# A change to a kernel

A Trainium2 kernel in raw Bass. Each change is traced through the code before it is run; then its result is given, and at the end why.

## The inputs

From the reference program:

~~~python
kernel_name = 'mk_xattn_ffn_d1_seqx_r8_88a702'
~~~

The reference program's inputs, by name, type and shape:

~~~text
x: float32 [1, 1024, 128]
ctx_1024: float32 [1, 6404, 128]
L0_xattn_Wq: float32 [128, 128]
L0_xattn_bq: float32 [128]
L0_xattn_Wk: float32 [128, 128]
L0_xattn_bk: float32 [128]
L0_xattn_Wv: float32 [128, 128]
L0_xattn_bv: float32 [128]
L0_xattn_Wo: float32 [128, 128]
L0_xattn_bo: float32 [128]
L0_ffn_ln1_w: float32 [128]
L0_ffn_ln1_b: float32 [128]
L0_ffn_ln2_w: float32 [128]
L0_ffn_ln2_b: float32 [128]
L0_ffn_Wqkv: float32 [128, 384]
L0_ffn_bqkv: float32 [384]
L0_ffn_Wo: float32 [128, 128]
L0_ffn_bo: float32 [128]
L0_ffn_gate_W: float32 [128, 8]
L0_ffn_fc1_w: float32 [8, 512, 128]
L0_ffn_fc1_b: float32 [8, 512]
L0_ffn_fc2_w: float32 [8, 128, 512]
L0_ffn_fc2_b: float32 [8, 128]
~~~

## The kernel

This version passes the check below. Parts that the changes do not touch are left out, as marked.

~~~python
from contextlib import ExitStack
import numpy as np
import concourse.bass as bass
from concourse import mybir
F32 = mybir.dt.float32
BF16 = mybir.dt.bfloat16
U32 = mybir.dt.uint32
ALU = mybir.AluOpType
ACT = mybir.ActivationFunctionType
AX = mybir.AxisListType
P = 128
D = 128
H, HD = 16, 8
N = 1024
NB = N // P
SK = 6404
KT = SK // P
TAIL = SK - KT * P
SKP = KT * P + 32
HG = 4
NG = H // HG
QH = 512
NHALF = N // QH
UNITS = NG * NHALF
QB = QH // P
PARTS = 3
PROD = PARTS * PARTS * HD
ROWS1 = 96
ROWS2 = ROWS1 + PARTS
VC = HD + 1
STEP = 3
TURNS = (KT - 2) // STEP
MCH = TURNS + 1
MK = SK // MCH
MW = SK - (MCH - 1) * MK
CW = 512
CHUNKS = -(-SK // CW)
VG = -(-KT // 4)
E, F, FC = 8, 512, 4
SCALE = float(np.float32(1.0) / np.sqrt(np.float32(HD)))
EPS = 1e-5
TILES = 2 * HG
SPU = 1 + HG * KT
APU = 1 + KT
ORDER = ((0, "max", 1, 2, "max", "values", "max", 3),
         (0, "max", 1, 2, "max", "values", "max", 3),
         (0, "max", 1, 2, "max", "values", 3))
assert MW <= 512 and SPU % 3 == 0 and TURNS * STEP == KT - 2
def with_output(step):
    return 1 if 2 <= step < UNITS else 0
def first_use(step):
    n = 1
    for s in range(step):
        n += TILES * MCH + with_output(s) + (1 if s < UNITS - 1 else 0)
    return n
def loop_use(step):
    return first_use(step) + with_output(step) + TILES - 1
def maxima_use(step):
    return first_use(step + 1) - 1
def output_use(u):
    return first_use(u + 2) + 1 if u + 2 < UNITS else first_use(UNITS) + u + 2 - UNITS
def build(nc, A):
    ctx = ExitStack()
    with ctx:
        def sb(name, shape, dt=F32):
            return ctx.enter_context(nc.sbuf_tensor(name, shape, dt))
        def sem(name):
            return ctx.enter_context(nc.semaphore(name))
        ps = ctx.enter_context(nc.psum_tensor("ps", [P, 8, 512], F32))
        ACC = 7
        score_bank = lambda n: 4 + n % 3
        kparts = nc.dram_tensor("kparts", [PARTS, P, SKP], BF16, kind="Internal").ap()
        qparts = nc.dram_tensor("qparts", [PARTS, P, N], BF16, kind="Internal").ap()
        k2parts = nc.dram_tensor("k2parts", [PARTS, P, N], BF16, kind="Internal").ap()
        q2parts = nc.dram_tensor("q2parts", [PARTS, P, N], BF16, kind="Internal").ap()
        KS = sb("KS", [P, 2, HG * SKP], BF16)
        keys = [KS[:, p, :].rearrange("r (h n) -> r h n", h=HG) for p in range(2)]
        ctxT = KS[:, 1, 0:2 * SK].bitcast(F32)
# ... lines 79 to 85 left out
        QU = sb("QU", [P, 3, HG, QH], BF16)
        V = sb("V", [P, KT, H, VC])
        V2 = V[:, :, :, :].rearrange("k t h c -> k (t h c)")[:, 0:NB * H * VC].rearrange(
            "k (t h c) -> k t h c", t=NB, h=H)
        VTAIL = sb("VTAIL", [P, NG, P])
        VST = sb("VST", [P, STEP, HG, 32])
        PR = sb("PR", [P, STEP, HG, QH])
        PRf = PR[:, :, :, :].rearrange("k a h q -> k (a h q)")
        PTAIL = sb("PTAIL", [P, QH])
        OA = sb("OA", [P, QH])
        OX = sb("OX", [P, NB, D])
        X = sb("X", [P, NB, D])
        Z = sb("Z", [P, NB, D])
        NX = sb("NX", [P, NB, D])
        XT = sb("XT", [P, N])
        PM = sb("PM", [P, HG, QB, MCH])
        C32 = sb("C32", [P, HG, QB])
        C3 = sb("C3", [P, HG, QB, PARTS], BF16)
        RD = sb("RD", [P, QB, HG])
# ... lines 105 to 110 left out
        ident = sb("ident", [P, P])
# ... lines 112 to 116 left out
        wq, wk, wv, wo, wo2 = (sb(n, [P, D]) for n in ("wq", "wk", "wv", "wo", "wo2"))
# ... lines 118 to 157 left out
        S = {n: sem(n) for n in names}
        kstored = [S["kstored0"], S["kstored1"]]
        keys_in = [S["keys_in0"], S["keys_in1"]]
        qu_in = [S["qu_in0"], S["qu_in1"], S["qu_in2"]]
        cwidth = lambda c: min(CW, SK - c * CW)
        PLAN = [("k", 0), ("k", 1), ("k", 2), ("q", 0)]
        PLAN += [x for n in range(VG) for x in ([("k", n + 3)] if n + 3 < CHUNKS else []) + [("v", n)]]
        PLAN += [("vt", 0)]
        def kts2(half):
            return (half + 1) * QB
        def cols2(half, kt):
            return max(0, kt - half * QB) * P
        BASE1 = output_use(UNITS - 1) + 1
        TILES2 = HG * QB
        def base2(step):
            return BASE1 + (TILES2 + 1) * step + max(0, step - 1)
        SBASE2 = [SPU * UNITS]
        ABASE2 = [APU * UNITS]
        for u in range(UNITS):
# ... lines 177 to 181 left out
            def put(dst, src, s):
                sp.dma_start(dst, src).then_inc(s, 16)
# ... lines 184 to 207 left out
            def stage_queries(u):
                g, half = divmod(u, NHALF)
                src = qparts[:, :, half * QH:(half + 1) * QH].rearrange("j (h d) n -> j d h n", d=HD)
                for j in range(PARTS):
                    for i in range(PARTS):
                        r = (PARTS * j + i) * HD
                        put(QU[r:r + HD, u % 3, :, :], src[i, :, g * HG:(g + 1) * HG, :], qu_in[u % 3])
            def stage_keys(g):
                src = kparts.rearrange("j (h d) n -> j d h n", d=HD)
                for j in range(PARTS):
                    for i in range(PARTS):
                        r = (PARTS * j + i) * HD
                        put(keys[g % 2][r:r + HD, :, :], src[j, :, g * HG:(g + 1) * HG, :], keys_in[g % 2])
# ... lines 221 to 270 left out
        def _(pool):
# ... lines 272 to 275 left out
            for h in range(HG):
                pool.memset(VTAIL[32 * h:32 * h + TAIL, :, 32 * h + HD:32 * h + VC], 1.0).then_inc(S["ones_set"], 1)
            pool.wait_ge(S["ones_set"], 3 + HG)
            pool.wait_ge(S["v_out"], VG)
            def stage(u, kt, slot):
                if u or not (isinstance(kt, int) and kt < STEP):
                    pool.wait_ge(S["av_done"], APU * u + kt - 1)
                g = u // NHALF
                pool.tensor_copy(VST[:, slot, :, 0:VC], V[:, bass.ds(kt, 1), g * HG:(g + 1) * HG, :]
                                 .rearrange("k a h c -> k (a h) c")).then_inc(S["vst_ready"], 1)
# ... lines 286 to 294 left out
        def _(act):
            def ln_sqrt(n):
                act.wait_ge(S["ln_var"], n)
                act.activation(sd[:, :], ve[:, :], ACT.Sqrt).then_inc(S["ln_sqrt"], 1)
            act.wait_ge(S["wkv_in"], 32)
            ln_sqrt(1)
            for kind, c in PLAN:
# ... lines 302 to 314 left out
                if kind == "q":
# ... lines 316 to 319 left out
                    for half in range(NHALF):
                        q = slice(half * QH, (half + 1) * QH)
                        act.wait_ge(S["q_r1"], half + 1)
                        act.activation(q3[:, 1, q], qr[:, q], ACT.Copy).then_inc(S["q_p2"], 1)
            def exp_tile(n, dst, src):
                act.wait_ge(S["s_ready"], n + 1)
                act.activation(dst, src, ACT.Exp).then_inc(S["exp_done"], 1)
            def exp_keys(u, kt, slot):
                if u or not (isinstance(kt, int) and kt < STEP):
                    act.wait_ge(S["av_done"], APU * u + kt - 1)
                for h in range(HG):
                    n = h if isinstance(kt, int) and kt == 0 else 1 + HG * kt + h
                    exp_tile(SPU * u + n, PR[:, slot, h, :], ps[:, score_bank(h if n is h else 1 + HG * slot + h), :])
            def shift_rows(u, dst, bank):
                for h in (0, 1):
                    act.activation(dst[:, h, :], ps[32 * h:32 * h + PARTS, bank, :], ACT.Copy)\
                       .then_inc(S["shift_rows"], 1)
            for step in range(UNITS + 1):
                u = step - 1
                if u >= 0:
                    exp_keys(u, 0, 0)
                    if u:
                        act.wait_ge(S["av_done"], 1 + APU * u)
                    exp_tile(SPU * u + HG, PTAIL[:, :], ps[:, score_bank(HG), :])
                    exp_keys(u, 1, 1)
                    with act.Fori(0, TURNS) as i:
                        for j in range(STEP):
                            exp_keys(u, i * STEP + (j + 2), (j + 2) % STEP)
                if step < UNITS:
                    n = maxima_use(step)
                    act.wait_ge(S["p1_ready"], n + 1)
                    shift_rows(step, QU[ROWS1:ROWS2, step % 3, :, :], 2 * (n % 2))
                if u >= 0:
                    act.wait_ge(S["av_done"], 1 + APU * (u + 1))
                    if u:
                        act.wait_ge(S["p1_free"], output_use(u - 1) + 1 + 2)
                    act.activation(OA[:, :], ps[:, ACC, :], ACT.Copy).then_inc(S["acc_copied"], 1)
            act.wait_ge(S["ot_psum"], 2)
            act.activation(XT[:, QH:N], ps[:, 1, :], ACT.Copy).then_inc(S["ot_ready"], 1)
# ... lines 359 to 362 left out
            for t, f, r in (("q2", qf, qr), ("k2", k2f, k2r)):
                parts = q3 if t == "q2" else k23
                act.wait_ge(S[t + "_f32"], 1)
                act.activation(parts[:, 0, :], f, ACT.Copy).then_inc(S[t + "_p1"], 1)
                act.wait_ge(S[t + "_r1"], 1)
                act.activation(parts[:, 1, :], r, ACT.Copy).then_inc(S[t + "_p2"], 1)
            for step in range(UNITS + 1):
                u = step - 1
                if u >= 0:
                    half = u % NHALF
                    for kt in range(kts2(half)):
                        a = ABASE2[u] + kt
                        act.wait_ge(S["av_done"], a - STEP + 2)
                        if u == 0 and kt == 0:
                            act.wait_ge(S["k2_p3"], 1)
                            act.wait_ge(S["q2stored"], 16)
                        c0 = cols2(half, kt)
                        for h in range(HG):
                            n = SBASE2[u] + HG * kt + h
                            exp_tile(n, PR[:, a % STEP, h, c0:QH], ps[:, score_bank(n), c0:QH])
                    act.wait_ge(S["av_done"], 1 + ABASE2[u + 1])
                    act.wait_ge(S["p1_free"], (base2(u + 1) if u else BASE1) + 2)
                    act.activation(OA[:, :], ps[:, ACC, :], ACT.Copy).then_inc(S["acc_copied"], 1)
                if step < UNITS:
                    n = base2(step) + TILES2
                    g, half = divmod(step, NHALF)
                    act.wait_ge(S["p1_ready"], n + 1)
                    shift_rows(step, q2s[ROWS1:ROWS2, g * HG:(g + 1) * HG, half * QH:(half + 1) * QH], 2 * (n % 2))
            act.wait_ge(S["o2t_psum"], 2)
            act.activation(XT[:, QH:N], ps[:, 1, :], ACT.Copy).then_inc(S["o2t_ready"], 1)
# ... lines 393 to 409 left out
        def _(dve):
            chained = [0]
            def link(ins):
                chained[0] += 1
                ins.then_inc(S["chain"], 1)
                dve.wait_ge(S["chain"], chained[0])
# ... lines 416 to 435 left out
            def over_rows(dst, in0, row, op):
                return dve.tensor_tensor(dst, in0, row[:, None, :].to_broadcast([P, NB, D]), op)
# ... lines 438 to 440 left out
            for kind, c in PLAN:
# ... lines 442 to 478 left out
                if kind == "vt":
                    dve.wait_ge(S["av_done"], 1)
                    dve.wait_ge(S["ones_set"], 3 + HG)
                    for h in range(HG):
                        r = slice(32 * h, 32 * h + TAIL)
                        i = dve.tensor_tensor(
                            VTAIL[r, :, 32 * h:32 * h + HD],
                            ps[r, 2, 0:D].rearrange("p (g h d) -> p g h d", g=NG, d=HD)[:, :, h, :],
                            vb[r, :, :].rearrange("p (g h) d -> p g h d", g=NG)[:, :, h, :], ALU.add)
                        i.then_inc(S["p1_free"], 1) if h >= 2 else None
            def negated_maxima_parts(partial):
                if partial is not None:
                    link(dve.tensor_reduce(C32[:, :, :], partial, AX.X, ALU.max, negate=True))
                for part in range(PARTS - 1):
                    link(dve.tensor_copy(C3[:, :, :, part], C32[:, :, :]))
                    link(dve.tensor_tensor(C32[:, :, :], C32[:, :, :], C3[:, :, :, part], ALU.subtract))
                dve.tensor_copy(C3[:, :, :, PARTS - 1], C32[:, :, :]).then_inc(S["max_parts"], 1)
            def negated_maxima_rows(dst, bank, n):
                dve.wait_ge(S["p1_ready"], n + 1)
                dve.tensor_copy(dst[:, 2, :], ps[64:64 + PARTS, bank, :]).then_inc(S["shift_rows2"], 1)
                dve.tensor_copy(dst[:, 3, :], ps[96:96 + PARTS, bank, :]).then_inc(S["p1_free"], 1)
            def normalise(g, half, n):
                bank = 2 * (n % 2)
                dve.wait_ge(S["p1_ready"], n + 1)
                t = ps[:, bank, :].rearrange("p (b h c) -> p b h c", b=QB, c=32)
                link(dve.reciprocal(RD[:, :, :], t[:, :, :, HD]))
                o = OX[:, half * QB:(half + 1) * QB, g * HG * HD:(g + 1) * HG * HD]
                dve.tensor_tensor(o.rearrange("p b (h d) -> p b h d", d=HD), t[:, :, :, 0:HD],
                                  RD[:, :, :, None].to_broadcast([P, QB, HG, HD]), ALU.mult)\
                   .then_inc(S["p1_free"], 1)
            def reduce_tile(n, t, slot, at):
                h, qp = divmod(t, 2)
                dve.wait_ge(S["p1_ready"], n + 1)
                dve.tensor_reduce(PM[:, h, 2 * qp:2 * qp + 2, at], ps[:, 2 * slot:2 * slot + 2, 0:MW],
                                  AX.X, ALU.max).then_inc(S["p1_free"], 1)
            first = slice(0, 1)
            reduce_tile(0, 0, 0, first)
            for step in range(UNITS):
                n = first_use(step)
                reduce_tile(n, 1, n % 2, first)
                if with_output(step):
                    normalise(*divmod(step - 2, NHALF), output_use(step - 2))
                for t in range(2, TILES):
                    n = loop_use(step) - TILES + t
                    reduce_tile(n, t, n % 2, first)
                n0 = loop_use(step)
                with dve.Fori(0, TURNS) as i:
                    for t in range(TILES):
                        reduce_tile(n0 + TILES * i + t, t, (n0 + t) % 2, bass.ds(i + 1, 1))
                n = n0 + TILES * TURNS
                dve.wait_ge(S["p1_free"], n + 2)
                negated_maxima_parts(PM[:, :, :, :])
                if step < UNITS - 1:
                    reduce_tile(n, 0, n % 2, first)
                n = maxima_use(step)
                negated_maxima_rows(QU[ROWS1:ROWS2, step % 3, :, :], 2 * (n % 2), n)
            for u in range(UNITS - 2, UNITS):
                normalise(*divmod(u, NHALF), output_use(u))
            dve.wait_ge(S["late_in"], 16 * 17)
            over_rows(X[:, :, :], X[:, :, :], rows["bo"], ALU.add).then_inc(S["nx_ready"], 1)
            dve.wait_ge(S["ot_psum"], 1)
# ... lines 540 to 573 left out
            for step in range(UNITS + 1):
                n0 = base2(step)
                if step < UNITS:
                    g, half = divmod(step, NHALF)
                    for t in range(TILES2):
                        h, qb = divmod(t, QB)
                        w = (half * QB + qb + 1) * P
                        n = n0 + t
                        slot = n % 2
                        dve.wait_ge(S["p1_ready"], n + 1)
                        tile = ps[:, 2 * slot:2 * slot + 2, :].rearrange("p a n -> p (a n)")
                        dve.tensor_reduce(C32[:, h, qb:qb + 1], tile[:, 0:w], AX.X, ALU.max, negate=True)\
                           .then_inc(S["p1_free"], 1)
                    n = n0 + TILES2
                    dve.wait_ge(S["p1_free"], n + 2)
                    negated_maxima_parts(None)
                    negated_maxima_rows(q2s[ROWS1:ROWS2, g * HG:(g + 1) * HG, half * QH:(half + 1) * QH],
                                        2 * (n % 2), n)
                if step > 0:
                    n = n0 + (TILES2 + 1 if step < UNITS else 0)
                    normalise(*divmod(step - 1, NHALF), n)
            link(over_rows(Z[:, :, :], Z[:, :, :], rows["bo2"], ALU.add))
            dve.wait_ge(S["o2t_psum"], 1)
            dve.tensor_copy(XT[:, 0:QH], ps[:, 0, :]).then_inc(S["o2t_ready"], 1)
# ... lines 598 to 653 left out
        def _(pe):
            def transposes(src, banks, ready):
                for half, bank in enumerate(banks):
                    for b in range(QB):
                        i = pe.transpose(ps[:, bank, b * P:(b + 1) * P], src[:, half * QB + b, :], ident[:, :])
                    i.then_inc(ready, 1)
            pe.wait_ge(S["wkv_in"], 32)
            seen = 0
            for kind, c in PLAN:
                if kind == "k":
# ... lines 664 to 667 left out
                    pe.matmul(ps[:, score_bank(c), 0:w], wk[:, :], ctxT[:, c * CW:c * CW + w],
                              start=True, stop=True).then_inc(S["k_proj"], 1)
                if kind == "q":
                    pe.wait_ge(S["xn_ready"], 1)
# ... lines 672 to 674 left out
                    for half in range(NHALF):
                        pe.wait_ge(S["xt_ready"], half + 1)
                        pe.matmul(ps[:, 2 + half, :], wq[:, :], XT[:, half * QH:(half + 1) * QH],
                                  start=True, stop=True).then_inc(S["q_proj"], 1)
                if kind == "v":
                    if c >= 2:
                        pe.wait_ge(S["v_out"], c - 1)
                    for t in range(4 * c, min(4 * c + 4, KT)):
                        i = pe.matmul(ps[:, c % 2, (t % 4) * D:(t % 4 + 1) * D], ctxT[:, t * P:(t + 1) * P],
                                      wv[:, :], start=True, stop=True)
                    i.then_inc(S["v_proj"], 1)
                if kind == "vt":
                    pe.wait_ge(S["q_f32"], NHALF)
                    for h in range(HG):
                        i = pe.matmul(ps[32 * h:32 * h + TAIL, 2, 0:D], ctxT[:, KT * P:SK], wv[:, :],
                                      start=True, stop=True, tile_position=(0, 32 * h))
                    i.then_inc(S["av_done"], 1)
            def fill(n):
                pe.wait_ge(S["p1_free"], n + 1)
            def max_tile(u, n, t, slot, k0):
                h, qp = divmod(t, 2)
                fill(n)
                for b in range(2):
                    q0 = (2 * qp + b) * P
                    i = pe.matmul(ps[:, 2 * slot + b, 0:MW], QU[0:ROWS1, u % 3, h, q0:q0 + P],
                                  keys[(u // NHALF) % 2][0:ROWS1, h, bass.ds(k0, MW)], start=True, stop=True)
                i.then_inc(S["p1_ready"], 1)
            def score_tile(u, kt, h, bank):
                n = SPU * u + (h if isinstance(kt, int) and kt == 0 else 1 + HG * kt + h)
                if not isinstance(n, int) or n >= 3:
                    pe.wait_ge(S["exp_done"], n - 2)
                pe.matmul(ps[:, bank, :], keys[(u // NHALF) % 2][0:ROWS2, h, bass.ds(kt * P, P)],
                          QU[0:ROWS2, u % 3, h, :], start=True, stop=True).then_inc(S["s_ready"], 1)
            def values(u, kt, slot):
                first = isinstance(kt, int) and kt == 0
                pe.wait_ge(S["exp_done"], SPU * u + (HG if first else 1 + HG * (kt + 1)))
                pe.wait_ge(S["vst_ready"], KT * u + kt + 1)
                if first and u:
                    pe.wait_ge(S["acc_copied"], u)
                for h in range(HG):
                    i = pe.matmul(ps[32 * h:32 * h + 32, ACC, :], VST[:, slot, h, :],
                                  PR[:, slot, h, :], start=first, stop=False, skip_group_check=True,
                                  tile_position=(0, 32 * h))
                i.then_inc(S["av_done"], 1)
                return i
            def maxima_rows(n):
                fill(n)
                for h in range(HG):
                    for b in range(QB):
                        i = pe.matmul(ps[32 * h:32 * h + PARTS, 2 * (n % 2), b * P:(b + 1) * P],
                                      C3[:, h, b, :], identb[:, :], start=True, stop=True,
                                      tile_position=(0, 32 * h))
                i.then_inc(S["p1_ready"], 1)
            def output_blocks(n, copies):
                pe.wait_ge(S["acc_copied"], copies)
                fill(n)
                for b in range(QB):
                    i = pe.transpose(ps[:, 2 * (n % 2), b * P:(b + 1) * P], OA[:, b * P:(b + 1) * P], ident[:, :])
                i.then_inc(S["p1_ready"], 1)
            pe.wait_ge(S["zrows_in"], 16)
            pe.wait_ge(S["v_out"], VG)
            def first_tile(u):
                g = u // NHALF
                pe.wait_ge(qu_in[u % 3], 16 * 9 * (u // 3 + 1))
                pe.wait_ge(keys_in[g % 2], 16 * (1 + 9 * (g // 2 + 1)))
                n = first_use(u) - 2 if u else 0
                max_tile(u, n, 0, n % 2, 0)
            first_tile(0)
            for step in range(UNITS + 1):
                u1, u2 = (step if step < UNITS else None), (step - 1 if step else None)
                def tile(*ts):
                    for t in ts if u1 is not None else ():
                        n = first_use(step) if t == 1 else loop_use(step) - TILES + t
                        max_tile(u1, n, t, n % 2, 0)
                def score(kt, *heads):
                    for h in heads:
                        score_tile(u2, kt, h, score_bank(1 + HG * kt + h))
                tile(1)
                if u2 is None:
                    tile(*range(2, TILES))
                else:
                    if u2:
                        pe.wait_ge(S["exp_done"], SPU * u2 - 2)
                    for h in range(HG):
                        if h < 2:
                            pe.wait_ge(S["shift_rows"], 2 * u2 + h + 1)
                        elif h == 2:
                            pe.wait_ge(S["shift_rows2"], u2 + 1)
                        else:
                            pe.wait_ge(S["p1_free"], maxima_use(u2) + 1 + 2)
                        score_tile(u2, 0, h, score_bank(h))
                    if step >= 2:
                        output_blocks(output_use(step - 2), step - 1)
                    pe.wait_ge(S["exp_done"], SPU * u2 + 2)
                    for h in range(HG):
                        i = pe.matmul(ps[32 * h:32 * h + 32, score_bank(HG), :],
                                      keys[(u2 // NHALF) % 2][0:ROWS2, h, KT * P:SKP], QU[0:ROWS2, u2 % 3, h, :],
                                      start=True, stop=True, tile_position=(0, 32 * h))
                    i.then_inc(S["s_ready"], 1)
                    tile(2)
                    score(1, 0)
                    tile(3)
                    score(1, 1, 2)
                    tile(4)
                    values(u2, 0, 0)
                    tile(5)
                    score(1, 3)
                    tile(6, 7)
                n0 = loop_use(step)
                with pe.Fori(0, TURNS) as i:
                    t = 0
                    for j in range(STEP):
                        for what in ORDER[j]:
                            if what == "max" and u1 is not None:
                                max_tile(u1, n0 + TILES * i + t, t, (n0 + t) % 2, i * MK + MK)
                                t += 1
                            if what == "values" and u2 is not None:
                                values(u2, i * STEP + (j + 1), (j + 1) % STEP)
                            if isinstance(what, int) and u2 is not None:
                                score_tile(u2, i * STEP + (j + 2), what, score_bank(1 + HG * (j + 2) + what))
                if u2 is not None:
                    values(u2, KT - 1, (KT - 1) % STEP)
                if u1 is not None:
                    if u1 < UNITS - 1:
                        first_tile(u1 + 1)
                    pe.wait_ge(S["max_parts"], u1 + 1)
                    maxima_rows(maxima_use(u1))
                if u2 is not None:
                    pe.matmul(ps[:, ACC, :], VTAIL[:, u2 // NHALF, :], PTAIL[:, :], start=False, stop=True,
                              skip_group_check=True).then_inc(S["av_done"], 1)
            output_blocks(output_use(UNITS - 1), UNITS)
            pe.wait_ge(S["late_in"], 16 * 17)
            pe.wait_ge(S["p1_free"], BASE1 + 2)
            transposes(OX, (0, 1), S["ot_psum"])
            pe.wait_ge(S["ot_ready"], 2)
            for half in range(NHALF):
                for b in range(QB):
                    t = half * QB + b
                    i = pe.matmul(ps[:, 2 + half, b * D:(b + 1) * D], XT[:, t * P:(t + 1) * P], wo[:, :],
                                  start=True, stop=True)
                i.then_inc(S["y_ready"], 1)
            pe.wait_ge(S["nx_ready"], 2)
# ... lines 817 to 831 left out
            for step in range(UNITS + 1):
                n0 = base2(step)
                u1, u2 = (step if step < UNITS else None), (step - 1 if step else None)
                def max_tiles(tiles):
                    g, half = divmod(u1, NHALF)
                    for t in tiles:
                        h, qb = divmod(t, QB)
                        head = g * HG + h
                        q0 = (half * QB + qb) * P
                        n = n0 + t
                        slot = n % 2
                        fill(n)
                        w = q0 + P
                        for a in range(0, w, 512):
                            b = min(512, w - a)
                            i = pe.matmul(ps[:, 2 * slot + a // 512, 0:b], q2s[0:ROWS1, head, q0:q0 + P],
                                          k2s[0:ROWS1, head, a:a + b], start=True, stop=True)
                        i = pe.matmul(ps[:, 2 * slot + q0 // 512, q0 % 512:q0 % 512 + P], identb[:, :], maskq[:, :],
                                      start=False, stop=True, skip_group_check=True)
                        i.then_inc(S["p1_ready"], 1)
                def values2(u, kt):
                    g, half = divmod(u, NHALF)
                    a = ABASE2[u] + kt
                    c0 = cols2(half, kt)
                    pe.wait_ge(S["exp_done"], SBASE2[u] + HG * (kt + 1))
                    if kt == 0:
                        pe.wait_ge(S["acc_copied"], UNITS + u)
                    for h in range(HG):
                        i = pe.matmul(ps[32 * h:32 * h + VC, ACC, c0:QH], V2[:, kt, g * HG + h, :],
                                      PR[:, a % STEP, h, c0:QH], start=(kt == 0), stop=(kt == kts2(half) - 1),
                                      skip_group_check=True, tile_position=(0, 32 * h))
                    i.then_inc(S["av_done"], 1)
                if u2 is not None:
                    g, half = divmod(u2, NHALF)
                    pe.wait_ge(S["shift_rows"], 2 * (UNITS + u2 + 1))
                    pe.wait_ge(S["p1_free"], base2(u2) + TILES2 + 1 + 2)
                    todo = list(range(TILES2)) if u1 is not None else []
                    per = -(-TILES2 // kts2(half))
                    for kt in range(kts2(half)):
                        c0 = cols2(half, kt)
                        masked = kt >= half * QB
                        for h in range(HG):
# ... lines 874 to 878 left out
                            if masked:
                                i = pe.matmul(ps[:, score_bank(n), c0:c0 + P], identb[:, :], maskk[:, :],
                                              start=False, stop=True, skip_group_check=True)
                            i.then_inc(S["s_ready"], 1)
                            if u1 is not None and todo and h < per:
                                max_tiles([todo.pop(0)])
                        if kt:
                            values2(u2, kt - 1)
                    if u1 is not None:
                        max_tiles(todo)
                    values2(u2, kts2(half) - 1)
                else:
                    max_tiles(range(TILES2))
                if u1 is not None:
                    pe.wait_ge(S["max_parts"], UNITS + u1 + 1)
                    maxima_rows(n0 + TILES2)
                if u2 is not None:
                    output_blocks(n0 + (TILES2 + 1 if u1 is not None else 0), UNITS + u2 + 1)
            pe.wait_ge(S["p1_free"], base2(UNITS) + 1 + 2)
            transposes(OX, (0, 1), S["o2t_psum"])
            pe.wait_ge(S["o2t_ready"], 2)
            for half in range(NHALF):
                for b in range(QB):
                    t = half * QB + b
                    i = pe.matmul(ps[:, 2 + half, b * D:(b + 1) * D], XT[:, t * P:(t + 1) * P], wo2[:, :],
                                  start=True, stop=True)
                i.then_inc(S["y2_ready"], 1)
            pe.wait_ge(S["n2_ready"], 1)
# ... lines 907 to 911 left out
            def up(m):
                half, e, c = m // (E * FC), (m // FC) % E, m % FC
                if m >= 4:
                    pe.wait_ge(S["h_gelu"], m - 3)
                pe.matmul(ps[:, m % 4, :], fc1[:, e, c * P:(c + 1) * P], XT[:, half * QH:(half + 1) * QH],
                          start=True, stop=True).then_inc(S["h_psum"], 1)
            def gate(k):
                half, e = divmod(k, E)
                if k >= 2:
                    pe.wait_ge(S["h_gated"], FC * (k - 1))
                pe.matmul(ps[:, 4 + k % 2, :], sel[:, e, :], gT3[:, half * QH:(half + 1) * QH],
                          start=True, stop=True).then_inc(S["g_psum"], 1)
            pe.wait_ge(S["moe_in"], 32)
            pe.wait_ge(S["dg_ready"], 1)
# ... lines 926 to 935 left out
            MM = NHALF * E * FC
# ... lines 937 to 957 left out
def kernel(**inputs):
# ... lines 959 to 974 left out
    arrays = {
# ... lines 976 to 986 left out
        "iota": np.tile(np.arange(E, dtype=np.float32), (P, 1)), "sel": sel,
# ... lines 988 to 991 left out
    dram = {n: nc.dram_tensor("in_" + n, v.shape, mybir.dt.from_np(v.dtype), kind="ExternalInput").ap()
            for n, v in arrays.items()}
    dram["out"] = nc.dram_tensor("out", (1, N, D), F32, kind="ExternalOutput").ap()
# ... lines 995 to 998 left out
~~~

## The check

Each version is built for the chip and then run in the instruction-level simulator with its race detector on. The run must end, and the outputs must be finite and agree with the reference within bounds. A version can fail by a data race, a semaphore race, a deadlock, NaN or inf, wrong values, a read of memory that it has not written, or a refusal by the build. The simulator fills memory that was never written with NaN and refuses most reads of bytes that still belong to an earlier tile.

## Change 1, to the kernel above

~~~diff
--- before.py
+++ after.py
@@ -39,26 +39,33 @@
 E, F, FC = 8, 512, 4
 SCALE = float(np.float32(1.0) / np.sqrt(np.float32(HD)))
 EPS = 1e-5
-TILES = 2 * HG
+TILES = HG * QB
+SLOTS = 4
+AHEAD = 2
 SPU = 1 + HG * KT
 APU = 1 + KT
-ORDER = ((0, "max", 1, 2, "max", "values", "max", 3),
-         (0, "max", 1, 2, "max", "values", "max", 3),
-         (0, "max", 1, 2, "max", "values", 3))
+ORDER = ((0, "max", "max", 1, 2, "max", "max", "values", "max", 3),
+         (0, "max", "max", 1, 2, "max", "max", "values", "max", 3),
+         (0, "max", "max", 1, 2, "max", "max", "values", "max", "max", 3))
 assert MW <= 512 and SPU % 3 == 0 and TURNS * STEP == KT - 2
+assert TILES % SLOTS == 0 and sum(o.count("max") for o in ORDER) == TILES
 def with_output(step):
     return 1 if 2 <= step < UNITS else 0
 def first_use(step):
-    n = 1
+    n = AHEAD
     for s in range(step):
-        n += TILES * MCH + with_output(s) + (1 if s < UNITS - 1 else 0)
+        n += TILES * MCH + with_output(s) + 1 - (AHEAD if s == UNITS - 1 else 0)
     return n
 def loop_use(step):
-    return first_use(step) + with_output(step) + TILES - 1
+    return first_use(step) + with_output(step) + TILES - AHEAD
+def tile_use(u, t):
+    if t < AHEAD:
+        return t if u == 0 else maxima_use(u - 1) - AHEAD + t
+    return first_use(u) + t - AHEAD if t < 2 * AHEAD else loop_use(u) - TILES + t
 def maxima_use(step):
     return first_use(step + 1) - 1
 def output_use(u):
-    return first_use(u + 2) + 1 if u + 2 < UNITS else first_use(UNITS) + u + 2 - UNITS
+    return first_use(u + 2) + AHEAD if u + 2 < UNITS else first_use(UNITS) + u + 2 - UNITS
 def build(nc, A):
     ctx = ExitStack()
     with ctx:
@@ -167,7 +174,8 @@
             return (half + 1) * QB
         def cols2(half, kt):
             return max(0, kt - half * QB) * P
-        BASE1 = output_use(UNITS - 1) + 1
+        BASE1 = output_use(UNITS - 1) + 1 + SLOTS - 2
+        READY2 = 1 - (SLOTS - 2)
         TILES2 = HG * QB
         def base2(step):
             return BASE1 + (TILES2 + 1) * step + max(0, step - 1)
@@ -328,8 +336,10 @@
                 if u or not (isinstance(kt, int) and kt < STEP):
                     act.wait_ge(S["av_done"], APU * u + kt - 1)
                 for h in range(HG):
-                    n = h if isinstance(kt, int) and kt == 0 else 1 + HG * kt + h
-                    exp_tile(SPU * u + n, PR[:, slot, h, :], ps[:, score_bank(h if n is h else 1 + HG * slot + h), :])
+                    first = isinstance(kt, int) and kt == 0
+                    n = h if first else 1 + HG * kt + h
+                    bank = score_bank(h if first else 1 + HG * slot + h)
+                    exp_tile(SPU * u + n, PR[:, slot, h, :], ps[:, bank, :])
             def shift_rows(u, dst, bank):
                 for h in (0, 1):
                     act.activation(dst[:, h, :], ps[32 * h:32 * h + PARTS, bank, :], ACT.Copy)\
@@ -348,11 +358,11 @@
                 if step < UNITS:
                     n = maxima_use(step)
                     act.wait_ge(S["p1_ready"], n + 1)
-                    shift_rows(step, QU[ROWS1:ROWS2, step % 3, :, :], 2 * (n % 2))
+                    shift_rows(step, QU[ROWS1:ROWS2, step % 3, :, :], n % SLOTS)
                 if u >= 0:
                     act.wait_ge(S["av_done"], 1 + APU * (u + 1))
                     if u:
-                        act.wait_ge(S["p1_free"], output_use(u - 1) + 1 + 2)
+                        act.wait_ge(S["p1_free"], output_use(u - 1) + 1 + SLOTS)
                     act.activation(OA[:, :], ps[:, ACC, :], ACT.Copy).then_inc(S["acc_copied"], 1)
             act.wait_ge(S["ot_psum"], 2)
             act.activation(XT[:, QH:N], ps[:, 1, :], ACT.Copy).then_inc(S["ot_ready"], 1)
@@ -386,7 +396,7 @@
                 if step < UNITS:
                     n = base2(step) + TILES2
                     g, half = divmod(step, NHALF)
-                    act.wait_ge(S["p1_ready"], n + 1)
+                    act.wait_ge(S["p1_ready"], n + READY2)
                     shift_rows(step, q2s[ROWS1:ROWS2, g * HG:(g + 1) * HG, half * QH:(half + 1) * QH], 2 * (n % 2))
             act.wait_ge(S["o2t_psum"], 2)
             act.activation(XT[:, QH:N], ps[:, 1, :], ACT.Copy).then_inc(S["o2t_ready"], 1)
@@ -483,9 +493,9 @@
                         r = slice(32 * h, 32 * h + TAIL)
                         i = dve.tensor_tensor(
                             VTAIL[r, :, 32 * h:32 * h + HD],
-                            ps[r, 2, 0:D].rearrange("p (g h d) -> p g h d", g=NG, d=HD)[:, :, h, :],
+                            ps[r, SLOTS - 1, 0:D].rearrange("p (g h d) -> p g h d", g=NG, d=HD)[:, :, h, :],
                             vb[r, :, :].rearrange("p (g h) d -> p g h d", g=NG)[:, :, h, :], ALU.add)
-                        i.then_inc(S["p1_free"], 1) if h >= 2 else None
+                        i.then_inc(S["p1_free"], 1)
             def negated_maxima_parts(partial):
                 if partial is not None:
                     link(dve.tensor_reduce(C32[:, :, :], partial, AX.X, ALU.max, negate=True))
@@ -494,46 +504,45 @@
                     link(dve.tensor_tensor(C32[:, :, :], C32[:, :, :], C3[:, :, :, part], ALU.subtract))
                 dve.tensor_copy(C3[:, :, :, PARTS - 1], C32[:, :, :]).then_inc(S["max_parts"], 1)
             def negated_maxima_rows(dst, bank, n):
-                dve.wait_ge(S["p1_ready"], n + 1)
+                dve.wait_ge(S["p1_ready"], n)
                 dve.tensor_copy(dst[:, 2, :], ps[64:64 + PARTS, bank, :]).then_inc(S["shift_rows2"], 1)
                 dve.tensor_copy(dst[:, 3, :], ps[96:96 + PARTS, bank, :]).then_inc(S["p1_free"], 1)
-            def normalise(g, half, n):
-                bank = 2 * (n % 2)
-                dve.wait_ge(S["p1_ready"], n + 1)
+            def normalise(g, half, bank, n):
+                dve.wait_ge(S["p1_ready"], n)
                 t = ps[:, bank, :].rearrange("p (b h c) -> p b h c", b=QB, c=32)
                 link(dve.reciprocal(RD[:, :, :], t[:, :, :, HD]))
                 o = OX[:, half * QB:(half + 1) * QB, g * HG * HD:(g + 1) * HG * HD]
                 dve.tensor_tensor(o.rearrange("p b (h d) -> p b h d", d=HD), t[:, :, :, 0:HD],
                                   RD[:, :, :, None].to_broadcast([P, QB, HG, HD]), ALU.mult)\
                    .then_inc(S["p1_free"], 1)
-            def reduce_tile(n, t, slot, at):
-                h, qp = divmod(t, 2)
+            def reduce_tile(n, t, bank, at):
+                h, qb = divmod(t, QB)
                 dve.wait_ge(S["p1_ready"], n + 1)
-                dve.tensor_reduce(PM[:, h, 2 * qp:2 * qp + 2, at], ps[:, 2 * slot:2 * slot + 2, 0:MW],
-                                  AX.X, ALU.max).then_inc(S["p1_free"], 1)
-            first = slice(0, 1)
-            reduce_tile(0, 0, 0, first)
+                dve.tensor_reduce(PM[:, h, qb, at], ps[:, bank, 0:MW], AX.X, ALU.max).then_inc(S["p1_free"], 1)
+            def reduce_first(u, tiles):
+                for t in tiles:
+                    n = tile_use(u, t)
+                    reduce_tile(n, t, n % SLOTS, slice(0, 1))
+            reduce_first(0, range(AHEAD))
             for step in range(UNITS):
-                n = first_use(step)
-                reduce_tile(n, 1, n % 2, first)
+                reduce_first(step, range(AHEAD, 2 * AHEAD))
                 if with_output(step):
-                    normalise(*divmod(step - 2, NHALF), output_use(step - 2))
-                for t in range(2, TILES):
-                    n = loop_use(step) - TILES + t
-                    reduce_tile(n, t, n % 2, first)
+                    n = output_use(step - 2)
+                    normalise(*divmod(step - 2, NHALF), n % SLOTS, n + 1)
+                reduce_first(step, range(2 * AHEAD, TILES))
                 n0 = loop_use(step)
                 with dve.Fori(0, TURNS) as i:
                     for t in range(TILES):
-                        reduce_tile(n0 + TILES * i + t, t, (n0 + t) % 2, bass.ds(i + 1, 1))
-                n = n0 + TILES * TURNS
-                dve.wait_ge(S["p1_free"], n + 2)
+                        reduce_tile(n0 + TILES * i + t, t, (n0 + t) % SLOTS, bass.ds(i + 1, 1))
+                dve.wait_ge(S["p1_free"], n0 + TILES * TURNS + SLOTS)
                 negated_maxima_parts(PM[:, :, :, :])
                 if step < UNITS - 1:
-                    reduce_tile(n, 0, n % 2, first)
+                    reduce_first(step + 1, range(AHEAD))
                 n = maxima_use(step)
-                negated_maxima_rows(QU[ROWS1:ROWS2, step % 3, :, :], 2 * (n % 2), n)
+                negated_maxima_rows(QU[ROWS1:ROWS2, step % 3, :, :], n % SLOTS, n + 1)
             for u in range(UNITS - 2, UNITS):
-                normalise(*divmod(u, NHALF), output_use(u))
+                n = output_use(u)
+                normalise(*divmod(u, NHALF), n % SLOTS, n + 1)
             dve.wait_ge(S["late_in"], 16 * 17)
             over_rows(X[:, :, :], X[:, :, :], rows["bo"], ALU.add).then_inc(S["nx_ready"], 1)
             dve.wait_ge(S["ot_psum"], 1)
@@ -580,7 +589,7 @@
                         w = (half * QB + qb + 1) * P
                         n = n0 + t
                         slot = n % 2
-                        dve.wait_ge(S["p1_ready"], n + 1)
+                        dve.wait_ge(S["p1_ready"], n + READY2)
                         tile = ps[:, 2 * slot:2 * slot + 2, :].rearrange("p a n -> p (a n)")
                         dve.tensor_reduce(C32[:, h, qb:qb + 1], tile[:, 0:w], AX.X, ALU.max, negate=True)\
                            .then_inc(S["p1_free"], 1)
@@ -588,10 +597,10 @@
                     dve.wait_ge(S["p1_free"], n + 2)
                     negated_maxima_parts(None)
                     negated_maxima_rows(q2s[ROWS1:ROWS2, g * HG:(g + 1) * HG, half * QH:(half + 1) * QH],
-                                        2 * (n % 2), n)
+                                        2 * (n % 2), n + READY2)
                 if step > 0:
                     n = n0 + (TILES2 + 1 if step < UNITS else 0)
-                    normalise(*divmod(step - 1, NHALF), n)
+                    normalise(*divmod(step - 1, NHALF), 2 * (n % 2), n + READY2)
             link(over_rows(Z[:, :, :], Z[:, :, :], rows["bo2"], ALU.add))
             dve.wait_ge(S["o2t_psum"], 1)
             dve.tensor_copy(XT[:, 0:QH], ps[:, 0, :]).then_inc(S["o2t_ready"], 1)
@@ -686,19 +695,17 @@
                 if kind == "vt":
                     pe.wait_ge(S["q_f32"], NHALF)
                     for h in range(HG):
-                        i = pe.matmul(ps[32 * h:32 * h + TAIL, 2, 0:D], ctxT[:, KT * P:SK], wv[:, :],
+                        i = pe.matmul(ps[32 * h:32 * h + TAIL, SLOTS - 1, 0:D], ctxT[:, KT * P:SK], wv[:, :],
                                       start=True, stop=True, tile_position=(0, 32 * h))
                     i.then_inc(S["av_done"], 1)
             def fill(n):
                 pe.wait_ge(S["p1_free"], n + 1)
-            def max_tile(u, n, t, slot, k0):
-                h, qp = divmod(t, 2)
+            def max_tile(u, n, t, bank, k0):
+                h, qb = divmod(t, QB)
                 fill(n)
-                for b in range(2):
-                    q0 = (2 * qp + b) * P
-                    i = pe.matmul(ps[:, 2 * slot + b, 0:MW], QU[0:ROWS1, u % 3, h, q0:q0 + P],
-                                  keys[(u // NHALF) % 2][0:ROWS1, h, bass.ds(k0, MW)], start=True, stop=True)
-                i.then_inc(S["p1_ready"], 1)
+                pe.matmul(ps[:, bank, 0:MW], QU[0:ROWS1, u % 3, h, qb * P:(qb + 1) * P],
+                          keys[(u // NHALF) % 2][0:ROWS1, h, bass.ds(k0, MW)],
+                          start=True, stop=True).then_inc(S["p1_ready"], 1)
             def score_tile(u, kt, h, bank):
                 n = SPU * u + (h if isinstance(kt, int) and kt == 0 else 1 + HG * kt + h)
                 if not isinstance(n, int) or n >= 3:
@@ -717,41 +724,40 @@
                                   tile_position=(0, 32 * h))
                 i.then_inc(S["av_done"], 1)
                 return i
-            def maxima_rows(n):
+            def maxima_rows(n, bank):
                 fill(n)
                 for h in range(HG):
                     for b in range(QB):
-                        i = pe.matmul(ps[32 * h:32 * h + PARTS, 2 * (n % 2), b * P:(b + 1) * P],
+                        i = pe.matmul(ps[32 * h:32 * h + PARTS, bank, b * P:(b + 1) * P],
                                       C3[:, h, b, :], identb[:, :], start=True, stop=True,
                                       tile_position=(0, 32 * h))
                 i.then_inc(S["p1_ready"], 1)
-            def output_blocks(n, copies):
+            def output_blocks(n, bank, copies):
                 pe.wait_ge(S["acc_copied"], copies)
                 fill(n)
                 for b in range(QB):
-                    i = pe.transpose(ps[:, 2 * (n % 2), b * P:(b + 1) * P], OA[:, b * P:(b + 1) * P], ident[:, :])
+                    i = pe.transpose(ps[:, bank, b * P:(b + 1) * P], OA[:, b * P:(b + 1) * P], ident[:, :])
                 i.then_inc(S["p1_ready"], 1)
             pe.wait_ge(S["zrows_in"], 16)
             pe.wait_ge(S["v_out"], VG)
-            def first_tile(u):
+            def first_tiles(u, *tiles):
+                for t in tiles if u < UNITS else ():
+                    n = tile_use(u, t)
+                    max_tile(u, n, t, n % SLOTS, 0)
+            def staged(u):
                 g = u // NHALF
                 pe.wait_ge(qu_in[u % 3], 16 * 9 * (u // 3 + 1))
                 pe.wait_ge(keys_in[g % 2], 16 * (1 + 9 * (g // 2 + 1)))
-                n = first_use(u) - 2 if u else 0
-                max_tile(u, n, 0, n % 2, 0)
-            first_tile(0)
+            staged(0)
+            first_tiles(0, *range(AHEAD))
             for step in range(UNITS + 1):
                 u1, u2 = (step if step < UNITS else None), (step - 1 if step else None)
-                def tile(*ts):
-                    for t in ts if u1 is not None else ():
-                        n = first_use(step) if t == 1 else loop_use(step) - TILES + t
-                        max_tile(u1, n, t, n % 2, 0)
                 def score(kt, *heads):
                     for h in heads:
                         score_tile(u2, kt, h, score_bank(1 + HG * kt + h))
-                tile(1)
+                first_tiles(step, *range(AHEAD, 2 * AHEAD))
                 if u2 is None:
-                    tile(*range(2, TILES))
+                    first_tiles(step, *range(2 * AHEAD, TILES))
                 else:
                     if u2:
                         pe.wait_ge(S["exp_done"], SPU * u2 - 2)
@@ -761,32 +767,33 @@
                         elif h == 2:
                             pe.wait_ge(S["shift_rows2"], u2 + 1)
                         else:
-                            pe.wait_ge(S["p1_free"], maxima_use(u2) + 1 + 2)
+                            pe.wait_ge(S["p1_free"], maxima_use(u2) + 1 + SLOTS)
                         score_tile(u2, 0, h, score_bank(h))
                     if step >= 2:
-                        output_blocks(output_use(step - 2), step - 1)
+                        n = output_use(step - 2)
+                        output_blocks(n, n % SLOTS, step - 1)
                     pe.wait_ge(S["exp_done"], SPU * u2 + 2)
                     for h in range(HG):
                         i = pe.matmul(ps[32 * h:32 * h + 32, score_bank(HG), :],
                                       keys[(u2 // NHALF) % 2][0:ROWS2, h, KT * P:SKP], QU[0:ROWS2, u2 % 3, h, :],
                                       start=True, stop=True, tile_position=(0, 32 * h))
                     i.then_inc(S["s_ready"], 1)
-                    tile(2)
+                    first_tiles(step, 4, 5)
                     score(1, 0)
-                    tile(3)
+                    first_tiles(step, 6, 7)
                     score(1, 1, 2)
-                    tile(4)
+                    first_tiles(step, 8, 9)
                     values(u2, 0, 0)
-                    tile(5)
+                    first_tiles(step, 10, 11)
                     score(1, 3)
-                    tile(6, 7)
+                    first_tiles(step, 12, 13, 14, 15)
                 n0 = loop_use(step)
                 with pe.Fori(0, TURNS) as i:
                     t = 0
                     for j in range(STEP):
                         for what in ORDER[j]:
                             if what == "max" and u1 is not None:
-                                max_tile(u1, n0 + TILES * i + t, t, (n0 + t) % 2, i * MK + MK)
+                                max_tile(u1, n0 + TILES * i + t, t, (n0 + t) % SLOTS, i * MK + MK)
                                 t += 1
                             if what == "values" and u2 is not None:
                                 values(u2, i * STEP + (j + 1), (j + 1) % STEP)
@@ -796,13 +803,15 @@
                     values(u2, KT - 1, (KT - 1) % STEP)
                 if u1 is not None:
                     if u1 < UNITS - 1:
-                        first_tile(u1 + 1)
+                        staged(u1 + 1)
+                        first_tiles(u1 + 1, *range(AHEAD))
                     pe.wait_ge(S["max_parts"], u1 + 1)
-                    maxima_rows(maxima_use(u1))
+                    maxima_rows(maxima_use(u1), maxima_use(u1) % SLOTS)
                 if u2 is not None:
                     pe.matmul(ps[:, ACC, :], VTAIL[:, u2 // NHALF, :], PTAIL[:, :], start=False, stop=True,
                               skip_group_check=True).then_inc(S["av_done"], 1)
-            output_blocks(output_use(UNITS - 1), UNITS)
+            n = output_use(UNITS - 1)
+            output_blocks(n, n % SLOTS, UNITS)
             pe.wait_ge(S["late_in"], 16 * 17)
             pe.wait_ge(S["p1_free"], BASE1 + 2)
             transposes(OX, (0, 1), S["ot_psum"])
@@ -891,9 +900,10 @@
                     max_tiles(range(TILES2))
                 if u1 is not None:
                     pe.wait_ge(S["max_parts"], UNITS + u1 + 1)
-                    maxima_rows(n0 + TILES2)
+                    maxima_rows(n0 + TILES2, 2 * ((n0 + TILES2) % 2))
                 if u2 is not None:
-                    output_blocks(n0 + (TILES2 + 1 if u1 is not None else 0), UNITS + u2 + 1)
+                    n = n0 + (TILES2 + 1 if u1 is not None else 0)
+                    output_blocks(n, 2 * (n % 2), UNITS + u2 + 1)
             pe.wait_ge(S["p1_free"], base2(UNITS) + 1 + 2)
             transposes(OX, (0, 1), S["o2t_psum"])
             pe.wait_ge(S["o2t_ready"], 2)
~~~

### Trace

1. The hunks in order.
 - Constants: `TILES` 8 to 16, new `SLOTS` 4 and `AHEAD` 2, a new `ORDER`, and the use-number functions `first_use`, `loop_use`, `tile_use`, `output_use`.
 - `BASE1` gains `SLOTS - 2`, and `READY2` is -1.
 - ACT: `exp_keys` is rewritten; the `shift_rows` bank becomes `n % SLOTS`; the `p1_free` wait and the second-phase `p1_ready` wait change.
 - DVE: the tail read moves from bank 2 to bank 3 with four `p1_free` increments; `negated_maxima_rows`, `normalise` and `reduce_tile` take a bank or a count; the step loop changes.
 - DVE phase two: waits use `READY2`.
 - PE: the tail matmul goes to bank 3; `max_tile` is one matmul in one bank; `maxima_rows` and `output_blocks` take a bank; `first_tiles` and `staged` replace `first_tile` and `tile`; the phase-two calls change.

2. Constants by value. KT = 50, TAIL = 4, TURNS = 16, MCH = 17, MK = 376, MW = 388, UNITS = 8, QB = 4. TILES = 16, so each tile is one head and one query block. The rows of `ORDER` hold 5, 5 and 6 "max" entries, 16 in all, so the assert holds and `t` runs 0 to 15. Scores 0, 1, 2, values, 3 keep their old sequence.

3. Does the use numbering match PE issue order? Unit 0 tiles 0 and 1 are uses 0 and 1; `first_use(0)` = 2.
 - Step 0: tiles 2 to 15 are uses 2 to 15, and `loop_use(0)` = 2+0+14 = 16. The loop covers 16 to 271. Then come the unit 1 tiles 0 and 1 (272, 273) and the maxima (274). `first_use(1)` = 2+272+0+1 = 275, so `maxima_use(0)` = 274 and `tile_use(1, 0)` = 272.
 - Step 2, with an output: tiles 2 and 3 at F, F+1; output at F+2 (`first_use(u + 2) + AHEAD`); tile 4 at `loop_use - 16 + 4` = F+1+14-12 = F+3; loop at F+15.
 - Step 7: no next tiles. The loop ends at F+15+256, the maxima take F+271, and `first_use(8)` = F+272+1+1-2 = F+272. Outputs 6 and 7 take `first_use(8)` and the next number.
 The numbering closes. In the loop `TILES * i` is a multiple of 4, so `(n0 + t) % SLOTS` is constant over turns.

4. Does DVE consume in that order? `reduce_first(step, range(2, 4))`, the optional `normalise`, `range(4, 16)`, the loop, the parts, then the next unit's tiles 0 and 1, then the rows. PE issues 2, 3, output, 4 onward, loop, next 0 and 1, maxima. The orders are the same. At step 8 `first_tiles` yields nothing because of `if u < UNITS`.

5. Slot recycling. The tail adds now leave `p1_free` at 4. `fill(n)` waits for n+1, which means 4+(n-3), so use n-4 has been freed; that is the previous user of bank n % 4. Use 4 waits for 5, the reduction of use 0. Use 3 in bank 3 waits for 4, all four tail adds reading `ps[r, SLOTS - 1, 0:D]`. Use 0 may start after only the first add, but it writes bank 0, while the adds read bank 3. A same-bank collision, which the Trainium skill's PSUM page calls a hardware error, does not arise.

6. Are banks 0 to 3 free of the prologue? Value projections use banks 0 and 1, and PE waits `v_out` VG before any tile. Query projections use banks 2 and 3. The tail matmul into bank 3 waits `q_f32` for NHALF = 2, which counts both halves; the lines that read and count them are partly left out. Use 2 in bank 2 follows that wait in PE order.

7. Does something overwrite the maxima bank while ACT still copies from it? `p1_free` for use n = `maxima_use(step)` comes from DVE only. The next bank user is n+4. At step+1 PE issues tiles 2 and 3 as n+1 and n+2, then waits `shift_rows` for `2 * u2 + h + 1` at h = 0 and 1, which covers both ACT copies. Use n+3, output or tile, and n+4 follow it. At step 8, n+1 and n+2 are outputs, also after the wait. For n = 274 the bank is 2 and the next user is 278, after those waits.

8. The waits with SLOTS. After use n is freed, `p1_free` = n+1+4. PE's `maxima_use(u2) + 1 + SLOTS` and ACT's `output_use(u - 1) + 1 + SLOTS` are exactly that. DVE's `n0 + TILES * TURNS + SLOTS` at step 0 is 16+256+4 = 276, the value after use 271. The pre-issued tiles 272 and 273 are not yet reduced and are not demanded, so DVE does not wait on itself.

9. Deadlock at the step end? PE issues 272 and 273 (needing 268 and 269 freed), then waits `max_parts`. DVE makes the parts after 271, with no need of 272. The maxima at 274 need 270 freed. DVE then reduces 272 and 273 and waits `p1_ready` 275. Progress is certain. OA: ACT's copy for u waits for normalise of u-1, whose output PE issues early in the same step. That closes too.

10. PM and C3 reuse. `reduce_first(step + 1, range(AHEAD))` writes column 0 after `link` has waited on the reduction over PM. Columns 1 to 16 come from `bass.ds(i + 1, 1)` with i from 0 to 15. The reduction input is [128, 388] and its output [128, 1], the free-axis form VectorE performs. C3 is rewritten only after `negated_maxima_rows` has waited for the maxima matmuls that read it. The matmul width of 388 fits one bank of 512 fp32.

11. Phase two. Let U = `output_use(7) + 1`; `p1_free` ends at U+4 and `p1_ready` at U. `BASE1` = U+2. `fill(BASE1)` needs U+3, `fill(BASE1 + 1)` needs U+4, and `fill(BASE1 + 2)` needs one phase-two release. That is the two-slot rule. After use n `p1_ready` = U+(n-BASE1)+1 = n-1 = n+`READY2`. ACT, the DVE reductions, rows and normalise all use that count. `BASE1 + 2` = U+4 means everything freed, as the PE wait before `transposes(OX, ...)` requires. The later `+ 2` waits keep that offset.

12. Signatures. `normalise(*divmod(...), bank, count)` is called in three places with banks `n % SLOTS` or `2 * (n % 2)`. `maxima_rows` has two calls and `output_blocks` three, all updated. In `exp_keys`, `first` replaces `n is h`; both hold exactly at kt = 0, and banks are unchanged.

13. The SP waits that restage QU and keys are left out; if they use these functions they move along, but this cannot be checked here. The remaining doubt is there and in the larger number of register expressions in the loops.

14. Forecast: nothing found breaks. The riskiest access is ACT's copy from the maxima bank, released only by DVE; it is closed by `pe.wait_ge(S["shift_rows"], 2 * u2 + h + 1)` ahead of use n+4. The version should pass.

Verdict before the run: it passes the check (chance of passing: 87 in 100).

### Result

The version passed the check.

## Why change 1 passed

A near version failed with a data race:

~~~text
PsumBankConflict: PSUM bank conflict (core 0): PE WRITE(ps) and the earlier DVE READ(ps) both use PSUM bank 2, partitions 96-127, and nothing orders them: the earlier instruction is DVE instruction #81 and engine PE is only synchronized with DVE instructions through #80.
Prior Instruction I-2520 : DVE TensorTensor out=[dt.float32@VTAIL_set+49248:[[512, 4], [128, 4], [1, 8]]] in=[dt.float32@ps_set+394264:[[4096, 4], [32, 4], [1, 8]], dt.float32@r_bv_set+12312:[[128, 4], [32, 4], [1, 8]]] op=AluOpType.add  update:S[p1_free]++1
[cut]
~~~

From that version to this one:

~~~diff
--- before.py
+++ after.py
@@ -494,5 +494,5 @@
                         i = dve.tensor_tensor(
                             VTAIL[r, :, 32 * h:32 * h + HD],
-                            ps[r, 2, 0:D].rearrange("p (g h d) -> p g h d", g=NG, d=HD)[:, :, h, :],
+                            ps[r, SLOTS - 1, 0:D].rearrange("p (g h d) -> p g h d", g=NG, d=HD)[:, :, h, :],
                             vb[r, :, :].rearrange("p (g h) d -> p g h d", g=NG)[:, :, h, :], ALU.add)
                         i.then_inc(S["p1_free"], 1)
@@ -696,5 +696,5 @@
                     pe.wait_ge(S["q_f32"], NHALF)
                     for h in range(HG):
-                        i = pe.matmul(ps[32 * h:32 * h + TAIL, 2, 0:D], ctxT[:, KT * P:SK], wv[:, :],
+                        i = pe.matmul(ps[32 * h:32 * h + TAIL, SLOTS - 1, 0:D], ctxT[:, KT * P:SK], wv[:, :],
                                       start=True, stop=True, tile_position=(0, 32 * h))
                     i.then_inc(S["av_done"], 1)
~~~

The rule comes from the code: `fill(n)` waits for `p1_free` to reach n + 1. Before any tile, `p1_free` is raised only by the four tail adds, once each, through the unconditional `i.then_inc(S["p1_free"], 1)`. The weak place is the first use of the bank that holds the tail projection, because it must wait for all four adds.

Use 3 goes to bank `n % SLOTS` = 3, and its fill waits for 4. The tail matmul and its read also stand in bank 3, through `ps[r, SLOTS - 1, 0:D]` and the matching matmul output. All four adds have therefore finished before that bank is overwritten. Uses 0, 1 and 2 may start after one, two and three adds, but they write banks 0, 1 and 2.

The near version differs only in placing the tail in bank 2. Use 2 writes that bank after a wait for 3, so the fourth add is not covered. The message says this: PE write and DVE read on bank 2, partitions 96-127, PE synchronized through DVE instruction #80 while the read is #81. I-2520 is an add into `VTAIL` that updates `p1_free`. The PE writer is cut; it is likely the matmul of use 2. The Trainium skill's PSUM page calls two engines in one bank and quadrant at once a collision error.

On a chip. No chip run of this version is shown, and a pass in the simulator leaves that open.

The trace in hindsight. Step 5 decided it: "Use 3 in bank 3 waits for 4, all four tail adds" is what the near version lacks, where use 2 in bank 2 waits for 3. The recount agrees: 272 uses for each unit's tiles, `maxima_use(0)` = 274, the DVE wait of 276, and `BASE1` two above the last first-phase use plus one.

Step 6 rested partly on left-out lines around `q_f32`, and step 13 left open the restaging waits on SP and the register expressions. The pass settles both for the simulator.

To carry over. When a change alters how many buffers rotate and lets a prologue seed the free count with several increments, check that the first use of the bank the prologue still reads waits for the last of those increments.
